# Attention start-up and load scheduling: group 0 stacks loaded in two halves, later loads moved, weight quantisation begun one batch later

A Trainium2 kernel in raw Bass, reviewed for correctness before it was run.

## The reference

~~~python
import numpy as np
import jax
import jax.numpy as jnp
def _softmax(x, axis=-1):
    return jax.nn.softmax(x, axis=axis)
def _gelu(x):
    return jax.nn.gelu(x, approximate=True)
def _silu(x):
    return jax.nn.silu(x)
def _sigmoid(x):
    return jax.nn.sigmoid(x)
def _layernorm(x, axis=-1, eps=1e-05):
    m = jnp.mean(x, axis=axis, keepdims=True)
    v = jnp.var(x, axis=axis, keepdims=True)
    return (x - m) / jnp.sqrt(v + eps)
def _scatter_add(tgt, idx, src, axis=0):
    return tgt.at[idx].add(src)
def _segment_sum(src, seg, n):
    return jax.ops.segment_sum(src, seg, n)
kernel_name = 'mk_seq_postln_d1_jaxref_r8_f0c93c'
def setup_inputs(seed: int=0):
    np.random.seed(seed)
    _w = jnp.asarray
    def _L0_attn_setup():
        import jax, jax.numpy as jnp
        import numpy as np
        D_MODEL = 256
        N_HEADS = 16
        HEAD_DIM = D_MODEL // N_HEADS
        B, T = (2, 256)
        key = jax.random.key(seed)
        ks = jax.random.split(key, 9)
        s = 0.02
        x = jax.random.normal(ks[0], (B, T, D_MODEL), dtype=jnp.float32)
        Wq = jax.random.normal(ks[1], (N_HEADS, D_MODEL, HEAD_DIM), dtype=jnp.float32) * s
        bq = jax.random.normal(ks[2], (N_HEADS, HEAD_DIM), dtype=jnp.float32) * s
        Wk = jax.random.normal(ks[3], (N_HEADS, D_MODEL, HEAD_DIM), dtype=jnp.float32) * s
        bk = jax.random.normal(ks[4], (N_HEADS, HEAD_DIM), dtype=jnp.float32) * s
        Wv = jax.random.normal(ks[5], (N_HEADS, D_MODEL, HEAD_DIM), dtype=jnp.float32) * s
        bv = jax.random.normal(ks[6], (N_HEADS, HEAD_DIM), dtype=jnp.float32) * s
        Wo = jax.random.normal(ks[7], (D_MODEL, D_MODEL), dtype=jnp.float32) * s
        bo = jax.random.normal(ks[8], (D_MODEL,), dtype=jnp.float32) * s
        return {'x': x, 'Wq': Wq, 'bq': bq, 'Wk': Wk, 'bk': bk, 'Wv': Wv, 'bv': bv, 'Wo': Wo, 'bo': bo}
    _L0_attn_in = _L0_attn_setup()
    def _L0_ffn_setup():
        import jax, jax.numpy as jnp
        import numpy as np
        B, S, H, I = (1, 64, 256, 768)
        def _quantized_matmul(x, w, scale):
            wq = w.astype(jnp.float8_e4m3fn).astype(x.dtype)
            y = jnp.einsum('bsi,io->bso', x, wq)
            return y * scale
        key = jax.random.key(seed)
        ks = jax.random.split(key, 7)
        return {'x': jax.random.normal(ks[0], (B, S, H), dtype=jnp.float32), 'gate_w': jax.random.normal(ks[1], (H, I), dtype=jnp.float32) * 0.02, 'up_w': jax.random.normal(ks[2], (H, I), dtype=jnp.float32) * 0.02, 'down_w': jax.random.normal(ks[3], (I, H), dtype=jnp.float32) * 0.02, 'gate_scale': jax.random.uniform(ks[4], (I,), dtype=jnp.float32, minval=0.5, maxval=1.5), 'up_scale': jax.random.uniform(ks[5], (I,), dtype=jnp.float32, minval=0.5, maxval=1.5), 'down_scale': jax.random.uniform(ks[6], (H,), dtype=jnp.float32, minval=0.5, maxval=1.5)}
    _L0_ffn_in = _L0_ffn_setup()
    _d = {'L0_attn_x': _L0_attn_in['x'], 'L0_attn_Wq': _L0_attn_in['Wq'], 'L0_attn_bq': _L0_attn_in['bq'], 'L0_attn_Wk': _L0_attn_in['Wk'], 'L0_attn_bk': _L0_attn_in['bk'], 'L0_attn_Wv': _L0_attn_in['Wv'], 'L0_attn_bv': _L0_attn_in['bv'], 'L0_attn_Wo': _L0_attn_in['Wo'], 'L0_attn_bo': _L0_attn_in['bo'], 'L0_ffn_gate_w': _L0_ffn_in['gate_w'], 'L0_ffn_up_w': _L0_ffn_in['up_w'], 'L0_ffn_down_w': _L0_ffn_in['down_w'], 'L0_ffn_gate_scale': _L0_ffn_in['gate_scale'], 'L0_ffn_up_scale': _L0_ffn_in['up_scale'], 'L0_ffn_down_scale': _L0_ffn_in['down_scale']}
    _x0 = _d['L0_attn_x']
    _d['L0_attn_x'] = jax.random.normal(jax.random.fold_in(jax.random.key(seed), 1), (8, 512, 256), dtype=_x0.dtype)
    del _x0
    return _d
def reference(L0_attn_x, L0_attn_Wq, L0_attn_bq, L0_attn_Wk, L0_attn_bk, L0_attn_Wv, L0_attn_bv, L0_attn_Wo, L0_attn_bo, L0_ffn_gate_w, L0_ffn_up_w, L0_ffn_down_w, L0_ffn_gate_scale, L0_ffn_up_scale, L0_ffn_down_scale):
    def _L0_attn_ref(x, Wq, bq, Wk, bk, Wv, bv, Wo, bo):
        import jax, jax.numpy as jnp
        import numpy as np
        D_MODEL = 256
        N_HEADS = 16
        HEAD_DIM = D_MODEL // N_HEADS
        B, T = (2, 256)
        Bn, Tn, C = x.shape
        H, _, D = Wq.shape
        scale = D ** (-0.5)
        q = jnp.einsum('btc,hcd->bhtd', x, Wq) + bq[None, :, None, :]
        k = jnp.einsum('btc,hcd->bhtd', x, Wk) + bk[None, :, None, :]
        v = jnp.einsum('btc,hcd->bhtd', x, Wv) + bv[None, :, None, :]
        scores = jnp.einsum('bhtd,bhsd->bhts', q, k) * scale
        neg = jnp.finfo(scores.dtype).min
        causal = jnp.triu(jnp.full((Tn, Tn), neg, dtype=scores.dtype), k=1)
        probs = jax.nn.softmax(scores + causal, axis=-1)
        y = jnp.einsum('bhts,bhsd->bhtd', probs, v)
        y = y.transpose(0, 2, 1, 3).reshape(Bn, Tn, H * D)
        return y @ Wo + bo
    def _L0_ffn_ref(x, gate_w, up_w, down_w, gate_scale, up_scale, down_scale):
        import jax, jax.numpy as jnp
        import numpy as np
        B, S, H, I = (1, 64, 256, 768)
        def _quantized_matmul(x, w, scale):
            wq = w.astype(jnp.float8_e4m3fn).astype(x.dtype)
            y = jnp.einsum('bsi,io->bso', x, wq)
            return y * scale
        gate = jax.nn.silu(_quantized_matmul(x, gate_w, gate_scale))
        up = _quantized_matmul(x, up_w, up_scale)
        fuse = gate * up
        return _quantized_matmul(fuse, down_w, down_scale)
    x = L0_attn_x
    x = _layernorm(x + _L0_attn_ref(x, L0_attn_Wq, L0_attn_bq, L0_attn_Wk, L0_attn_bk, L0_attn_Wv, L0_attn_bv, L0_attn_Wo, L0_attn_bo), axis=-1)
    x = _layernorm(x + _L0_ffn_ref(x, L0_ffn_gate_w, L0_ffn_up_w, L0_ffn_down_w, L0_ffn_gate_scale, L0_ffn_up_scale, L0_ffn_down_scale), axis=-1)
    return x
_drawn_inputs = setup_inputs
def setup_inputs(seed=0):
    import zlib
    import numpy as np
    out = dict(_drawn_inputs(seed))
    spreads = {}
    factors = {'L0_attn_Wq': 8.0,
     'L0_attn_bq': 8.0,
     'L0_attn_Wk': 8.0,
     'L0_attn_bk': 8.0,
     'L0_attn_Wv': 4.706,
     'L0_attn_bv': 8.0,
     'L0_attn_Wo': 4.076,
     'L0_attn_bo': 2.935,
     'L0_ffn_gate_scale': 5.308,
     'L0_ffn_up_scale': 6.17,
     'L0_ffn_down_scale': 5.974}
    for name, (base, spread) in spreads.items():
        noise = np.random.default_rng([zlib.crc32(name.encode()), seed]).standard_normal(out[name].shape)
        drawn = base * np.exp(spread * noise) if base else spread * noise
        out[name] = jnp.asarray(drawn.astype(out[name].dtype))
    for name, factor in factors.items():
        out[name] = (out[name] * factor).astype(out[name].dtype)
    return out
~~~

## The kernel before

This version passed the check below.

Parts that the change does not touch are left out, as marked.

~~~python
import concourse.bass as bass
from concourse import mybir
from concourse.alu_op_type import AluOpType as ALU
from contextlib import ExitStack
F32 = mybir.dt.float32
F32R = mybir.dt.float32r
BF16 = mybir.dt.bfloat16
FP8 = mybir.dt.float8e4
ACT = mybir.ActivationFunctionType
AX = mybir.AxisListType
def layer(nc, x, xT_in, wq, bq, wk, bk, wv, bv, wo, bo, gate_w, up_w, down_w, gate_s, up_s, down_s, out):
    B, T, C = x.shape
    D = 16
    H = C // D
    HG = 4
    G = H // HG
    P = 128
    TB = T // P
    KC = C // P
    I = gate_w.shape[1]
    IC = I // P
    SCALE = float(D) ** -0.5
    EPS = 1e-5
    NP = 6
    RM, RP = 2, 2 + NP * D
    MG = 5
    RA = RP + -(-P // MG)
    R0 = RP // 32 * 32
    HW = 32
    NCONST = 2
    NLATE = 5
    CONSTS = 8 + 2 * MG
    QC = KC * I // 4
    NQ = 3 * KC * I // QC
    QW = 8 * NQ // 3
    W = B * G
    NU = 10
    NM = 6
    q_scratch = nc.dram_tensor("q_scratch", (H * D, NP, T), BF16, kind="Internal").ap()
    k_scratch = nc.dram_tensor("k_scratch", (H * D, NP, T), BF16, kind="Internal").ap()
    m_scratch = nc.dram_tensor("m_scratch", (G, TB, RM, HG, P), BF16, kind="Internal").ap()
    ctx = ExitStack()
    with ctx:
        def sb(name, shape, dt=F32):
            return ctx.enter_context(nc.sbuf_tensor(name, shape, dt))
        def sem(name):
            return ctx.enter_context(nc.semaphore(name))
        ident = sb("ident", [P, P])
# ... lines 49 to 51 left out
        b_q, b_k = sb("b_q", [P, KC]), sb("b_k", [P, KC])
        b_v, b_o, s_down = sb("b_v", [P, C]), sb("b_o", [P, C]), sb("s_down", [P, C])
        s_gate, s_up = sb("s_gate", [P, IC]), sb("s_up", [P, IC])
        w_gate, w_up = sb("w_gate", [P, KC, I], F32R), sb("w_up", [P, KC, I], F32R)
        w_down = sb("w_down", [P, IC, C], F32R)
# ... lines 57 to 67 left out
        veps2, rstd2 = sb("veps2", [P, TB]), sb("rstd2", [P, TB])
        zero_rows = sb("zero_rows", [RM, T], BF16)
        warm, act_warm = sb("warm", [P, T], BF16), sb("act_warm", [P, TB])
        attention = ExitStack()
        place = [attention]
        names = iter(("xT", "part", "rest", "q_st", "k_st", "v_st", "nmax", "mpart", "mrow",
                      "probs", "yT", "rsum", "yn", "ynT",
                      "y_sum", "y_out", "hT_h", "hT_l", "sgate", "f_full", "f_h", "f_l"))
        def carve(cols, dt=F32):
            return place[0].enter_context(nc.sbuf_tensor(next(names), [P, cols], dt))[:, :]
        xT = carve(2 * KC * T).rearrange("p (z k t) -> p z k t", z=2, k=KC)
        part = carve(4 * 3 * T, BF16).rearrange("p (n a t) -> p n a t", n=4, a=3)
        rest = carve(2 * T).rearrange("p (z t) -> p z t", z=2)
        q_st = carve(H * T, BF16).rearrange("p (g h t) -> p g h t", g=G, h=HG)
        k_st = carve(H * T, BF16).rearrange("p (g h t) -> p g h t", g=G, h=HG)
        v_st = carve(2 * TB * H * HW).rearrange("p (z b h w) -> p z b h w", z=2, b=TB, h=H)
        nmax = carve(TB * HG).rearrange("p (b h) -> p b h", b=TB)
# ... lines 85 to 92 left out
        place[0] = ctx
        y_sum = carve(TB * C).rearrange("p (b c) -> p b c", b=TB)
        y_out = carve(TB * C).rearrange("p (b c) -> p b c", b=TB)
        hT_h, hT_l = (carve(2 * KC * T, F32R).rearrange("p (z k t) -> p z k t", z=2, k=KC) for _ in range(2))
        sgate = carve(3 * T).rearrange("p (z t) -> p z t", z=3)
        f_full = carve(3 * T).rearrange("p (z t) -> p z t", z=3)
        f_h, f_l = (carve(2 * IC * T, F32R).rearrange("p (z k t) -> p z k t", z=2, k=IC) for _ in range(2))
        ps = ctx.enter_context(nc.psum_tensor("ps", [P, 8, T], F32))
        MX, TM, YB, MB = 2, 5, 6, 7
        max_bf = ps[:, TM, :].bitcast(BF16)
        row_halves = [ps[0:RM, bank, :].bitcast(BF16) for bank in (0, YB)]
        GATE, UP, DOWN = (2, 3, 0), (4, 5, 1), 6
        LAST = (6, 7, 2, 4)
        resid_v = resid[:, :].rearrange("p (n b c) -> p n b c", n=B, b=TB)
        means_v = means[:, :].rearrange("p (n b) -> p n b", n=B)
        rstd_v = rstd[:, :].rearrange("p (n b) -> p n b", n=B)
        q_in, k_in, bias_in = sem("q_in"), sem("k_in"), sem("bias_in")
        const_in, late_in = sem("const_in"), sem("late_in")
        warm_ready, act_warmed, zeros_loaded = sem("warm_ready"), sem("act_warmed"), sem("zeros_loaded")
        pool_const = sem("pool_const")
        mask_filled, mask_filled_late = sem("mask_filled"), sem("mask_filled_late")
        dve_const = sem("dve_const")
        xT_loaded = [sem("xT_loaded0"), sem("xT_loaded1")]
        x_loaded = [sem("x_loaded0"), sem("x_loaded1")]
        qk_full, hi_ready = sem("qk_full"), sem("hi_ready")
        rest_ready = sem("rest_ready")
        mid_ready = [sem(f"mid_ready{k}") for k in range(4)]
        lo_ready = [sem(f"lo_ready{k}") for k in range(4)]
        part_stored = [sem(f"part_stored{k}") for k in range(4)]
        v_full, v_out = sem("v_full"), sem("v_out")
        stack_loaded = [sem(f"stack_loaded{g}") for g in range(G)]
        max_full, max_taken = sem("max_full"), sem("max_taken")
        mhi_ready, mpart_ready = sem("mhi_ready"), sem("mpart_ready")
        mT_full, mT_out = sem("mT_full"), sem("mT_out")
        rows_full, rows_out = sem("rows_full"), sem("rows_out")
        mrow_stored = [sem(f"mrow_stored{g}") for g in range(G)]
        mrow_loaded = [sem(f"mrow_loaded{g}") for g in range(G)]
        st_full, exp_done = sem("st_full"), sem("exp_done")
        masked = sem("masked")
        pv_done = sem("pv_done")
        yT_out = sem("yT_out")
        yt_full, sum_ready, yn_ready = sem("yt_full"), sem("sum_ready"), sem("yn_ready")
        ynT_full, ynT_out = sem("ynT_full"), sem("ynT_out")
        xb_ready = sem("xb_ready")
        o_full, o_out = sem("o_full"), sem("o_out")
        st1_ready, mom_ready = sem("st1_ready"), sem("mom_ready")
        mom_copied, veps_ready, rstd_ready = sem("mom_copied"), sem("veps_ready"), sem("rstd_ready")
        quant, w_loaded = sem("quant"), [sem(f"w_loaded{m}") for m in range(3)]
# ... lines 141 to 146 left out
        st2_ready, mom2_ready, y_ready = sem("st2_ready"), sem("mom2_ready"), sem("y_ready")
        stored = sem("stored")
        def wait(eng, s, value):
            if value > 0:
                eng.wait_ge(s, value)
        ONES = 1.0019378662109375
        def fill_mask(eng, stack, rows, g):
            return eng.tensor_copy(stack[R0:RA, g:g + 2].rearrange("p g h (b t) -> p (g h b) t", b=TB),
                                   rows[R0:RA, :].unsqueeze(1).to_broadcast([RA - R0, 2 * HG * TB, P]))
        block = ctx.enter_context(nc.Block())
        MAXIMA = ((3, (0, 1)), (2, (0, 1)), (3, (2, 3)), (2, (2, 3)), (1, (0, 1, 2, 3)), (0, (0, 1, 2, 3)))
        def max_cols(u, h):
            i, heads = MAXIMA[u]
            at = (h - heads[0]) * (T if i > 1 else P * (i + 1))
            return MX + 2 * (u % 2) + at // T, at % T
        def prob_cols(j, h):
            return ((h, 0), (HG + h, 0), (2 * HG + h // 2, 2 * P * (h % 2)), (HG + h, 3 * P))[j]
        def groups_done(n, t):
            return NU * (G * n + 2 * t + 2)
        def attention_over(eng):
            for s, count in [(st_full, NU * W), (max_full, NM * W), (pv_done, 2 * W), (mT_full, W),
                             (late_in, 16 * NLATE)]:
                eng.wait_ge(s, count)
            for k in range(4):
                eng.wait_ge(part_stored[k], 48 * B)
                eng.wait_ge(lo_ready[k], B)
                eng.wait_ge(mrow_stored[k], 16 * (B if k else B - 1))
        @block.sync
        def _(sp):
            def store_parts(n, k):
                dst = (q_scratch if k % 2 == 0 else k_scratch)[P * (k // 2):P * (k // 2) + P]
                for g in (2 * (k // 2), 2 * (k // 2) + 1):
                    wait(sp, stack_loaded[g], n * 48 - 16)
                sp.wait_ge(mid_ready[k], n + 1)
                if k % 2 == 0:
                    sp.dma_start(dst[:, 0:3, :], part[:, k, 0:1, :].to_broadcast([P, 3, T])).then_inc(part_stored[k], 16)
                    sp.dma_start(dst[:, 3:5, :], part[:, k, 1:2, :].to_broadcast([P, 2, T])).then_inc(part_stored[k], 16)
                    sp.wait_ge(lo_ready[k], n + 1)
                    sp.dma_start(dst[:, 5:6, :], part[:, k, 2:3, :]).then_inc(part_stored[k], 16)
                else:
                    sp.dma_start(dst[:, 3:5, :], part[:, k, 0:2, :]).then_inc(part_stored[k], 16)
                    sp.dma_start(dst[:, 5:6, :], part[:, k, 0:1, :]).then_inc(part_stored[k], 16)
                    sp.wait_ge(lo_ready[k], n + 1)
                    sp.dma_start(dst[:, 0:3, :], part[:, k, :, :]).then_inc(part_stored[k], 16)
            def load_stack(n, g):
                t = g // 2
                if n:
                    sp.wait_ge(st_full, NU * (G * (n - 1) + g + 1))
                sp.wait_ge(part_stored[2 * t], (n + 1) * 48)
                sp.wait_ge(part_stored[2 * t + 1], (n + 1) * 48)
                rows = slice(64 * g, 64 * g + 64)
                sp.dma_start(q_st[RM:RP, g], q_scratch[rows].rearrange("(h d) a t -> (d a) h t", d=D)).then_inc(stack_loaded[g], 16)
                sp.dma_start(k_st[RM:RP, g], k_scratch[rows].rearrange("(h d) a t -> (d a) h t", d=D)).then_inc(stack_loaded[g], 16)
                if n:
                    sp.dma_start(q_st[0:RM, g], zero_rows[:, :].unsqueeze(1).to_broadcast([RM, HG, T])).then_inc(stack_loaded[g], 16)
            def store_mrow(n, g):
                sp.wait_ge(mT_out, n * G + g + 1)
                sp.dma_start(m_scratch[g].rearrange("i a h p -> (i a h) p"), mrow[0:TB * RM * HG, :]).then_inc(mrow_stored[g], 16)
            def load_mrow(n, g):
                sp.wait_ge(mrow_stored[g], (n + 1 if g else n) * 16)
                sp.dma_start(q_st[0:RM, g].rearrange("a h (i p) -> a h i p", i=TB),
                             m_scratch[g].rearrange("i a h p -> a h i p")).then_inc(mrow_loaded[g], 16)
            def load_xT(n):
                wait(sp, v_full, 2 * (n - 1))
                wait(sp, qk_full, 4 * (n - 1))
                sp.dma_start(xT[:, n % 2], xT_in[n]).then_inc(xT_loaded[n % 2], 16)
            def load_x(n):
                sp.dma_start(resid_v[:, n], x[n].rearrange("(b p) c -> p b c", p=P)).then_inc(x_loaded[n % 2], 16)
            def load_raw(m):
                w, q = ((gate_w, KC), (up_w, KC), (down_w, IC))[m]
                sp.dma_start(w_raw[m][:].rearrange("p (k n) -> p k n", k=q),
                             w.rearrange("(k p) n -> p k n", p=P)).then_inc(w_loaded[m], 16)
            load_xT(0)
            for dst, src in ((b_q, bq), (b_k, bk)):
                sp.dma_start(dst[:], src).then_inc(bias_in, 16)
            sp.wait_ge(dve_const, 1)
            sp.dma_start(q_st[0:RM].rearrange("p g h t -> p (g h) t"),
                         zero_rows[:, :].unsqueeze(1).to_broadcast([RM, G * HG, T])).then_inc(zeros_loaded, 16)
            sp.dma_start(w_v[:], wv.rearrange("(k p) n -> p k n", p=P)).then_inc(const_in, 16)
            sp.dma_start(b_v[:], bv.partition_broadcast(P)).then_inc(const_in, 16)
            store_parts(0, 0)
            sp.wait_ge(lo_ready[1], 1)
            sp.dma_start(k_scratch[0:P, 0:3, :], part[:, 1, :, :]).then_inc(part_stored[1], 16)
            sp.wait_ge(mask_filled, 3)
            load_stack(0, 0)
            load_stack(0, 1)
            load_xT(1)
            store_parts(0, 2)
            store_parts(0, 3)
            sp.wait_ge(mask_filled, 4)
            load_stack(0, 2)
            for n in range(B):
                nxt = n + 1 < B
                load_stack(n, 3)
                store_mrow(n, 1)
                load_mrow(n, 1)
                if n == 0:
                    sp.dma_start(w_o[:], wo.rearrange("(k p) n -> p k n", p=P)).then_inc(late_in, 16)
                    for dst, src in ((b_o, bo), (s_down, down_s)):
                        sp.dma_start(dst[:], src.partition_broadcast(P)).then_inc(late_in, 16)
                    for dst, src in ((s_gate, gate_s), (s_up, up_s)):
                        sp.dma_start(dst[:], src).then_inc(late_in, 16)
                    load_x(0)
                    load_raw(0)
                if nxt:
                    load_x(n + 1)
                    store_parts(n + 1, 0)
                    store_parts(n + 1, 1)
                store_mrow(n, 2)
                load_mrow(n, 2)
                if nxt:
                    load_stack(n + 1, 0)
                    load_stack(n + 1, 1)
                if n in (1, 3):
                    load_raw((n + 1) // 2)
                store_mrow(n, 3)
                load_mrow(n, 3)
                if nxt:
                    store_parts(n + 1, 2)
                    store_parts(n + 1, 3)
                if n + 2 < B:
                    load_xT(n + 2)
                if nxt:
                    store_mrow(n + 1, 0)
                    load_mrow(n + 1, 0)
                    load_stack(n + 1, 2)
            for n in range(B - 1):
                sp.wait_ge(y_ready, (n + 1) * TB)
                sp.dma_start(out[n].rearrange("(b p) c -> p b c", p=P), y_out).then_inc(stored, 16)
            for v in range(2):
                sp.wait_ge(y_ready, (B - 1) * TB + 2 * v + 2)
                sp.dma_start(out[B - 1, 2 * P * v:2 * P * v + 2 * P].rearrange("(b p) c -> p b c", p=P),
                             y_out[:, 2 * v:2 * v + 2]).then_inc(stored, 16)
            sp.wait_ge(stored, 16 * (B + 1))
        @block.gpsimd
        def _(pool):
            pool.memset(mask_q[:], 0.0).then_inc(pool_const, 1)
            pool.memset(mask_k[:], 0.0).then_inc(pool_const, 1)
            pool.memset(ident_bf[:], 0.0).then_inc(pool_const, 1)
            pool.memset(ident[:], 0.0).then_inc(pool_const, 1)
            pool.memset(half[:], -0.5).then_inc(pool_const, 1)
            done = [5]
            def refill(tile, fill, compare, base, pattern, channel):
                pool.wait_ge(pool_const, done[0])
# ... lines 291 to 293 left out
            for a in range(MG):
                refill(mask_q[:], 2.0 ** (-24 * a), ALU.not_equal, MG * RP - a, [[1, P]], -MG)
            for e in range(MG):
                refill(mask_k[:], -2.0 ** (24 * e - 4), ALU.not_equal, MG * RP - e, [[1, P]], -MG)
            refill(mask_k[:], -2.0 ** (24 * MG - 4), ALU.is_ge, MG - 1 - MG * RP, [[-1, P]], MG)
            refill(ident_bf[:], 1.0, ALU.not_equal, 0, [[-1, P]], 1)
            refill(ident[:], 1.0, ALU.not_equal, 0, [[-1, P]], 1)
            assert done[0] == CONSTS
            pool.memset(k_st[0:RM, 2:G].rearrange("p g h t -> p (g h t)").bitcast(F32), ONES).then_inc(mask_filled_late, 1)
            def add_bias(n):
                pool.wait_ge(x_loaded[n % 2], (n // 2 + 1) * 16)
                if n == 0:
                    pool.wait_ge(late_in, 16 * NLATE)
                r = resid_v[:, n]
                pool.tensor_tensor(r, r, b_o[:].unsqueeze(1).to_broadcast([P, TB, C]), ALU.add).then_inc(xb_ready, 1)
            def lo_part(n, k):
                pool.wait_ge(mid_ready[k], n + 1)
# ... lines 311 to 353 left out
        def _(act):
            def hi_part(n, k, bank=MB):
                bias = (b_q if k % 2 == 0 else b_k)[:, k // 2:k // 2 + 1]
                wait(act, part_stored[k], n * 48)
                act.wait_ge(qk_full, n * 4 + k + 1)
                act.activation(part[:, k, 0, :], ps[:, bank, :], ACT.Identity, bias=bias).then_inc(hi_ready, 1)
            def mid_part(n, k, src=None):
                act.wait_ge(rest_ready, n * 4 + k + 1)
                act.activation(part[:, k, 1, :], rest[:, k % 2, :] if src is None else src, ACT.Copy).then_inc(mid_ready[k], 1)
            def empty_mT(w):
                act.wait_ge(mT_full, w + 1)
                v = w - 1
                wait(act, mrow_stored[v % G], (v // G + 1 if v % G else v // G) * 16)
                act.activation(mrow[0:TB * RM * HG, :], max_bf[0:TB * RM * HG, 0:P], ACT.Copy).then_inc(mT_out, 1)
            def empty_ynT(n, c, bank=TM):
                act.wait_ge(ynT_full, n * 2 + c + 1)
# ... lines 370 to 393 left out
            for m in (0, 1):
                mid_part(0, m, probs[:, m, :])
            dst = k_scratch[0:P]
            act.wait_ge(mid_ready[1], 1)
            act.dma_start(dst[:, 3:5, :], part[:, 1, 0:2, :]).then_inc(part_stored[1], 16)
            act.dma_start(dst[:, 5:6, :], part[:, 1, 0:1, :]).then_inc(part_stored[1], 16)
            for m in (2, 3):
                hi_part(0, m, MX + m)
            for m in (2, 3):
                mid_part(0, m, probs[:, m, :])
            act.wait_ge(rows_full, 1)
            act.activation(q_st[0:RM, 0, 0:2, :].rearrange("a h t -> a (h t)"), row_halves[0], ACT.Copy).then_inc(mT_out, 1)
            for n in range(B):
                for g in range(G):
# ... lines 408 to 413 left out
                    if last_n and g == 2:
                        for k in range(4):
                            act.wait_ge(part_stored[k], 48 * B)
                            act.wait_ge(lo_ready[k], B)
                    if last_n and g > 1:
# ... lines 419 to 438 left out
                    if g == 3:
                        empty_ynT(n, 0, MB if last_n else TM)
                    if split:
                        mid_part(n + 1, g + 1)
            empty_y(W - 1)
            attention_over(act)
            def silu(n, ic):
                act.wait_ge(gu_full, n * IC + ic + 1)
                wait(act, f_ready, n * IC + ic - 2)
                act.activation(sgate[:, ic % 3, :], ps[:, GATE[ic % 3], :], ACT.Silu, scale=s_gate[:, ic:ic + 1]).then_inc(sg_ready, 1)
            def f_hi(n, par, ic):
                act.wait_ge(f_ready, n * IC + ic + 1)
# ... lines 451 to 464 left out
        def _(dve):
            dve.memset(zero_rows[:], 0.0).then_inc(dve_const, 1)
            dve.memset(warm[:], 0.0).then_inc(warm_ready, 1)
            dve.memset(k_st[0:RM, 0:2].rearrange("p g h t -> p (g h t)").bitcast(F32), ONES).then_inc(dve_const, 1)
            dve.wait_ge(pool_const, 5 + MG)
            for g in (0, 2):
                fill_mask(dve, q_st, mask_q, g).then_inc(mask_filled, 1)
            def first_rest(k):
                dve.wait_ge(hi_ready, k + 1)
# ... lines 474 to 478 left out
            def rest_part(n, k):
                if n > 1 or k > 1:
                    dve.wait_ge(lo_ready[(k + 2) % 4], n if k < 2 else n + 1)
                dve.wait_ge(hi_ready, n * 4 + k + 1)
                dve.scalar_tensor_tensor(rest[:, k % 2, :], ps[:, MB, :], (b_q, b_k)[k % 2][:, k // 2:k // 2 + 1],
                                         part[:, k, 0, :], ALU.add, ALU.subtract).then_inc(rest_ready, 1)
            def quantize(q):
# ... lines 486 to 492 left out
                if step == 0:
                    d = dve.tensor_scalar(qa[:], w, 240.0, -240.0, ALU.min, ALU.max, saturate=False)
                elif step == 1:
                    d = dve.tensor_scalar(q_t[:], w, 0.5, 240.0, ALU.mult, ALU.min)
                elif step == 2:
                    d = dve.tensor_scalar(qb[:], q_t[:], -240.0, None, ALU.max, saturate=False)
                elif step == 3:
                    d = dve.scalar_tensor_tensor(q_d[:], qb[:], 2.0, qa[:], ALU.mult, ALU.subtract)
                elif step == 4:
                    d = dve.tensor_scalar(q_t[:], qb[:], 1.5e36, 0.0, ALU.mult, ALU.mult)
                elif step == 5:
                    d = dve.tensor_scalar(q_d[:], q_d[:], 1.5 * 2 ** 27, -1.5 * 2 ** 27, ALU.add, ALU.add)
                elif step == 6:
                    d = dve.tensor_tensor(q_t[:], q_t[:], qa[:], ALU.add)
                else:
                    d = dve.tensor_tensor(to, q_t[:], q_d[:], ALU.add)
                d.then_inc(quant, 1)
            def first_step(w):
                return 3 * (w - 2) + 3 * max(w + 2 - W, 0)
            def take_max(w, u):
                i, heads = MAXIMA[u]
                bank = MX + 2 * (u % 2)
                dve.wait_ge(max_full, NM * w + u + 1)
                if u == 0:
                    wait(dve, mpart_ready, w)
                if i > 1:
                    src = ps[:, bank:bank + 2, 0:P * (i + 1)]
                elif i == 1:
                    src = ps[:, bank:bank + 2, :].rearrange("p b (h t) -> p (b h) t", h=2)
                else:
                    src = ps[:, bank, :].rearrange("p (h t) -> p h t", h=HG)
                dve.tensor_reduce(nmax[:, i, heads[0]:heads[-1] + 1], src, AX.X, ALU.max, negate=True).then_inc(max_taken, 1)
            def split_max(w):
                dve.wait_ge(max_taken, NM * w + NM)
                wait(dve, mT_full, w)
                dve.tensor_copy(mpart[:, :, 0, :], nmax).then_inc(mhi_ready, 1)
# ... lines 529 to 575 left out
            for k in (0, 2):
# ... lines 577 to 580 left out
                dve.wait_ge(pool_const, 6 + 2 * MG)
                fill_mask(dve, k_st, mask_k, k).then_inc(mask_filled, 1)
            for z in range(2):
                dve.memset(v_st[:, z, :, :, D:HW], 0.0).then_inc(dve_const, 1)
                dve.wait_ge(dve_const, 2 * z + 3)
                dve.memset(v_st[:, z, :, :, D:D + 1], 1.0).then_inc(dve_const, 1)
            dve.wait_ge(const_in, 16 * NCONST)
            empty_v(0, 0, YB)
            empty_v(0, 1, MB)
            for w in range(2):
                for u in range(NM):
                    take_max(w, u)
                    if w and u == 0:
                        dve.wait_ge(mT_full, 1)
                        dve.tensor_copy(q_st[0:RM, 0, 2:4, :].rearrange("a h t -> a (h t)"), row_halves[1]).then_inc(rows_out, 1)
                split_max(w)
            for n in range(B):
                for g in range(G):
                    w = G * n + g
                    more, split, last_n = w + 2 < W, n + 1 < B and g in (0, 2), n == B - 1
                    if more:
                        take_max(w + 2, 0)
                    if w > 1:
                        quantize(first_step(w))
                    if split:
                        rest_part(n + 1, g)
                    if g == 1 and n:
                        empty_o(n - 1, 0)
                    if g == 3 and n + 1 < B:
                        empty_v(n + 1, 0)
                    if last_n and g == 2:
                        for k in range(4):
                            dve.wait_ge(part_stored[k], 48 * B)
                            dve.wait_ge(lo_ready[k], B)
                    if last_n and g > 1:
                        h_lo(g - 2, g - 2, 0, MB)
                    if g > 1 and n:
                        take_stats(n - 1, 2 * g - 4)
                        take_stats(n - 1, 2 * g - 3)
                    if more:
                        take_max(w + 2, 1)
                        take_max(w + 2, 2)
                    if last_n and g > 1:
                        h_lo(g - 2, g - 2, 1, MB)
                    if w:
                        normalize_y(w - 1)
                    if w > 1:
                        quantize(first_step(w) + 1)
                    if more:
                        take_max(w + 2, 3)
                    if g == 3 and n:
                        take_moments(n - 1)
                    if split:
                        rest_part(n + 1, g + 1)
                    if g == 1 and n:
                        empty_o(n - 1, 1)
                    if g == 3 and n + 1 < B:
                        empty_v(n + 1, 1)
                    if w > 1:
                        quantize(first_step(w) + 2)
                    if more:
                        take_max(w + 2, 4)
                        take_max(w + 2, 5)
                        split_max(w + 2)
                    else:
                        for q in range(3):
                            quantize(first_step(w) + 3 + q)
                    if last_n and g == 1:
                        norm_in(0)
                        norm_in(1)
            normalize_y(W - 1)
            attention_over(dve)
            def fuse(n, ic):
                dve.wait_ge(sg_ready, n * IC + ic + 1)
                wait(dve, flo_ready, n * IC + ic - 2)
                dve.scalar_tensor_tensor(f_full[:, ic % 3, :], ps[:, UP[ic % 3], :], s_up[:, ic:ic + 1],
                                         sgate[:, ic % 3, :], ALU.mult, ALU.mult).then_inc(f_ready, 1)
            def sum_out(n, v):
                dve.wait_ge(down_full, n * 2 + v + 1)
                if v == 0:
                    wait(dve, y_ready, n * TB)
                y = y_sum[:, 2 * v:2 * v + 2]
                if n + 1 < B:
                    down_v = ps[:, DOWN + v, :].rearrange("p (b c) -> p b c", b=2)
                else:
                    down_v = ps[:, LAST[2 * v]:LAST[2 * v + 1] + 1:LAST[2 * v + 1] - LAST[2 * v], 0:C]
                dve.tensor_tensor(y, down_v,
                                  s_down[:].unsqueeze(1).to_broadcast([P, 2, C]), ALU.mult).then_inc(down_out, 1)
                dve.wait_ge(down_out, n * 2 + v + 1)
                dve.tensor_tensor(y, y, resid_v[:, n, 2 * v:2 * v + 2], ALU.add).then_inc(ysum_ready, 1)
# ... lines 671 to 695 left out
            for n in range(B):
# ... lines 697 to 716 left out
                if nxt:
# ... lines 718 to 721 left out
                    fuse(n + 1, 5)
                else:
                    out_stats(n, 1)
                    out_moments(n)
                    norm_out(n)
        @block.tensor
        def _(pe):
            OUT = {"qk": (rest_ready, 4), "v": (v_out, 2), "ynT": (ynT_out, 2), "o": (o_out, 2), "hT": (hlo_ready, 2)}
# ... lines 730 to 736 left out
            def halves(half):
                return range(2) if half is None else (half,)
            def project_qk(n, k, half=None, bank=MB):
                if not half:
# ... lines 741 to 760 left out
            def transpose_max(w):
                pe.wait_ge(mpart_ready, w + 1)
                if w >= G and w % G in (1, 2):
                    pe.wait_ge(ynT_out, 2 * (w // G - 1) + w % G)
                pe.transpose(max_bf[0:TB * RM * HG, 0:P], mpart.rearrange("p i a h -> p (i a h)"), ident_bf[:]).then_inc(mT_full, 1)
            def first_rows():
                pe.wait_ge(mpart_ready, 1)
                for v in range(2):
                    for h in range(2):
                        for i in range(TB):
                            m = pe.transpose(row_halves[v][:, T * h + P * i:T * h + P * i + P], mpart[:, i, :, 2 * v + h], ident_bf[:])
                    m.then_inc(mT_full if v else rows_full, 1)
            def transpose_y(w):
                pe.wait_ge(yT_out, w + 1)
# ... lines 775 to 777 left out
            def transpose_yn(n, c, w=None):
                if w is None:
                    take_bank(n, "ynT", c)
                else:
                    pe.wait_ge(max_taken, NM * min(w + 2, W - 1) + 4)
                pe.wait_ge(yn_ready, n * 4 + 2 * c + 2)
                for tb in range(TB):
                    m = pe.transpose(ps[:, MB if w is None else TM, P * tb:P * tb + P], yn[:, tb, P * c:P * c + P], ident[:])
                m.then_inc(ynT_full, 1)
            def project_o(n, v, half=None):
                if not half:
                    take_bank(n, "o", v)
                    if n == 0:
                        pe.wait_ge(late_in, 16 * NLATE)
                    pe.wait_ge(ynT_out, (n + 1) * 2)
                project(half, v, ynT, w_o, o_full)
            def scores_max(w, u):
                i, heads = MAXIMA[u]
                g, q = w % G, slice(P * i, P * i + P)
                if u == 0:
                    if w == 2:
                        pe.wait_ge(mask_filled_late, 1)
                        pe.wait_ge(mask_filled, 4)
                    pe.wait_ge(stack_loaded[g], (w // G + 1) * 48 - 16)
                wait(pe, max_taken, NM * w + u - 1)
                if u == 1 and w > 1:
                    pe.wait_ge(mT_out, w)
                for h in heads:
                    bank, c0 = max_cols(u, h)
                    if i:
                        pe.matmul(ps[:, bank, c0:c0 + P * i], q_st[0:RP, g, h, q], k_st[0:RP, g, h, 0:P * i], start=True, stop=True)
                    m = pe.matmul(ps[:, bank, c0 + P * i:c0 + P * i + P], q_st[0:RA, g, h, q], k_st[0:RA, g, h, q], start=True, stop=True)
                m.then_inc(max_full, 1)
            def scores(w, u):
                g = w % G
                if w == 0 and u == 0:
                    pe.wait_ge(mT_out, 1)
                    pe.wait_ge(rows_out, 1)
                elif u == 0:
                    pe.wait_ge(mrow_loaded[g], (w // G + 1 if g else w // G) * 16)
                wait(pe, exp_done, NU * w + u - 1)
                if u < HG:
                    parts = ((u, 0, 0),)
                elif u < 2 * HG:
                    parts = ((u - HG, 1, 0), (u - HG, 3, 3 * P))
                else:
                    parts = ((2 * (u - 2 * HG), 2, 0), (2 * (u - 2 * HG) + 1, 2, 2 * P))
                for h, j, c0 in parts:
                    m = pe.matmul(ps[:, u % 2, c0:c0 + T - P * j], k_st[0:RP, g, h, P * j:P * j + P], q_st[0:RP, g, h, P * j:T],
                                  start=True, stop=True)
                m.then_inc(st_full, 1)
            def attend(w, j):
                g = w % G
                for h in range(HG):
                    u, c0 = prob_cols(j, h)
                    m = pe.matmul(ps[HW * h:HW * h + HW, YB, P * j:T], v_st[:, (w // G) % 2, j, HG * g + h, :],
                                  probs[:, u, c0:c0 + T - P * j], start=j == 0, stop=j == TB - 1)
                return m
            def attend_first(w):
                pe.wait_ge(masked, 4 * w + 1)
# ... lines 838 to 849 left out
            def first_hT(n, c):
                take_bank(n, "hT", c)
                pe.wait_ge(h_ready, (n + 1) * TB)
                transpose_h(n, c, MB)
            def keep_warm(count):
                for _ in range(count):
                    pe.matmul(ps[:, 1, :], warm[:, 0:P], warm[:], start=True, stop=True)
            pe.wait_ge(warm_ready, 1)
            keep_warm(10)
            pe.wait_ge(q_in, 16)
            project_qk(0, 0, None, MX)
            pe.wait_ge(k_in, 16)
            for k in range(1, 4):
                project_qk(0, k, None, MX + k)
            pe.wait_ge(const_in, 16 * NCONST)
            project_v(0, 0, None, YB)
            project_v(0, 1, None, MB)
            last[0] = (0, "v", 1)
            keep_warm(12)
            pe.wait_ge(pool_const, CONSTS)
            pe.wait_ge(dve_const, 6)
            pe.wait_ge(zeros_loaded, 16)
            pe.wait_ge(mask_filled, 3)
            pe.wait_ge(rest_ready, 4)
            for u in range(NM):
                scores_max(0, u)
                if u:
                    keep_warm(2)
            def work(n, g, i, half):
                if n + 1 < B and g in (0, 2):
                    project_qk(n + 1, g + i, half)
                elif n and g == 1:
                    project_o(n - 1, i, half)
                elif n + 1 < B and g == 3:
                    project_v(n + 1, i, half)
                elif n + 1 == B and g > 1 and half == 0:
# ... lines 886 to 888 left out
            scores_max(1, 1)
            keep_warm(2)
            scores_max(1, 2)
            scores(0, 0)
# ... lines 893 to 898 left out
            for n in range(B):
                for g in range(G):
# ... lines 901 to 936 left out
                    if g == 3:
                        transpose_yn(n, 0, w if n + 1 < B else None)
                    if more:
                        scores_max(w + 2, 5)
# ... lines 941 to 959 left out
            def down(n, par, nxt):
                wait(pe, down_out, n * 2)
                pe.wait_ge(hlo_ready, (n + 2) * 2 if nxt else B * 2)
                def one(tb, ic, o):
                    for f in (f_h, f_l):
                        m = pe.matmul(o, f[:, par, ic, P * tb:P * tb + P], w_down[:, ic, :],
                                      start=ic == 0 and f is f_h, stop=ic == IC - 1 and f is f_l)
                    return m
                if nxt:
                    for tb in range(TB):
# ... lines 970 to 973 left out
                        if tb % 2:
                            m.then_inc(down_full, 1)
                else:
                    for ic in range(IC):
                        pe.wait_ge(flo_ready, n * IC + ic + 1)
# ... lines 979 to 1011 left out
def kernel(**inputs):
# ... lines 1013 to 1028 left out
    args = [nc.dram_tensor("in_" + n, a[n].shape, mb.dt.from_np(a[n].dtype), kind="ExternalInput").ap() for n in names]
    out = nc.dram_tensor("out", a["attn_x"].shape, mb.dt.float32, kind="ExternalOutput").ap()
    layer(nc, *args, out)
    r = run(nc, [{"in_" + n: a[n] for n in names}], core_ids=[0])
    return r.results[0]["out"]
~~~

## The change

The change shortens the start of the attention phase. Group 0's first q and k stacks arrive in two-head halves, each with its own semaphore, so the first score maxima can begin after half of the data. Loads that are not needed early (residual input, the first two raw FFN weights, FFN scales) move later in the sync queue, and the scales get their own semaphore. Because the first two raw weights arrive later, the 96 vector-engine quantisation steps start at batch 1. They run three per group, and the remaining steps are packed into the last two groups.

~~~diff
--- before.py
+++ after.py
@@ -27,9 +27,9 @@
     RA = RP + -(-P // MG)
     R0 = RP // 32 * 32
     HW = 32
     NCONST = 2
-    NLATE = 5
+    NLATE, NSCALE = 2, 3
     CONSTS = 8 + 2 * MG
     QC = KC * I // 4
     NQ = 3 * KC * I // QC
     QW = 8 * NQ // 3
@@ -106,9 +106,9 @@
         resid_v = resid[:, :].rearrange("p (n b c) -> p n b c", n=B, b=TB)
         means_v = means[:, :].rearrange("p (n b) -> p n b", n=B)
         rstd_v = rstd[:, :].rearrange("p (n b) -> p n b", n=B)
         q_in, k_in, bias_in = sem("q_in"), sem("k_in"), sem("bias_in")
-        const_in, late_in = sem("const_in"), sem("late_in")
+        const_in, late_in, scales_in = sem("const_in"), sem("late_in"), sem("scales_in")
         warm_ready, act_warmed, zeros_loaded = sem("warm_ready"), sem("act_warmed"), sem("zeros_loaded")
         pool_const = sem("pool_const")
         mask_filled, mask_filled_late = sem("mask_filled"), sem("mask_filled_late")
         dve_const = sem("dve_const")
@@ -119,8 +119,9 @@
         mid_ready = [sem(f"mid_ready{k}") for k in range(4)]
         lo_ready = [sem(f"lo_ready{k}") for k in range(4)]
         part_stored = [sem(f"part_stored{k}") for k in range(4)]
         v_full, v_out = sem("v_full"), sem("v_out")
+        half_loaded = [sem("half_loaded0"), sem("half_loaded1")]
         stack_loaded = [sem(f"stack_loaded{g}") for g in range(G)]
         max_full, max_taken = sem("max_full"), sem("max_taken")
         mhi_ready, mpart_ready = sem("mhi_ready"), sem("mpart_ready")
         mT_full, mT_out = sem("mT_full"), sem("mT_out")
@@ -160,13 +161,15 @@
             at = (h - heads[0]) * (T if i > 1 else P * (i + 1))
             return MX + 2 * (u % 2) + at // T, at % T
         def prob_cols(j, h):
             return ((h, 0), (HG + h, 0), (2 * HG + h // 2, 2 * P * (h % 2)), (HG + h, 3 * P))[j]
+        def stack_count(n, g):
+            return 48 * (n + 1) - (16 if g else 48)
         def groups_done(n, t):
             return NU * (G * n + 2 * t + 2)
         def attention_over(eng):
             for s, count in [(st_full, NU * W), (max_full, NM * W), (pv_done, 2 * W), (mT_full, W),
-                             (late_in, 16 * NLATE)]:
+                             (late_in, 16 * NLATE), (scales_in, 16 * NSCALE)]:
                 eng.wait_ge(s, count)
             for k in range(4):
                 eng.wait_ge(part_stored[k], 48 * B)
                 eng.wait_ge(lo_ready[k], B)
@@ -175,9 +178,12 @@
         def _(sp):
             def store_parts(n, k):
                 dst = (q_scratch if k % 2 == 0 else k_scratch)[P * (k // 2):P * (k // 2) + P]
                 for g in (2 * (k // 2), 2 * (k // 2) + 1):
-                    wait(sp, stack_loaded[g], n * 48 - 16)
+                    wait(sp, stack_loaded[g], stack_count(n - 1, g))
+                    if n and g == 0:
+                        for v in range(2):
+                            sp.wait_ge(half_loaded[v], 32)
                 sp.wait_ge(mid_ready[k], n + 1)
                 if k % 2 == 0:
                     sp.dma_start(dst[:, 0:3, :], part[:, k, 0:1, :].to_broadcast([P, 3, T])).then_inc(part_stored[k], 16)
                     sp.dma_start(dst[:, 3:5, :], part[:, k, 1:2, :].to_broadcast([P, 2, T])).then_inc(part_stored[k], 16)
@@ -227,9 +233,14 @@
             store_parts(0, 0)
             sp.wait_ge(lo_ready[1], 1)
             sp.dma_start(k_scratch[0:P, 0:3, :], part[:, 1, :, :]).then_inc(part_stored[1], 16)
             sp.wait_ge(mask_filled, 3)
-            load_stack(0, 0)
+            for k in range(2):
+                sp.wait_ge(part_stored[k], 48)
+            for v in range(2):
+                rows, heads = slice(32 * v, 32 * v + 32), slice(2 * v, 2 * v + 2)
+                sp.dma_start(q_st[RM:RP, 0, heads], q_scratch[rows].rearrange("(h d) a t -> (d a) h t", d=D)).then_inc(half_loaded[v], 16)
+                sp.dma_start(k_st[RM:RP, 0, heads], k_scratch[rows].rearrange("(h d) a t -> (d a) h t", d=D)).then_inc(half_loaded[v], 16)
             load_stack(0, 1)
             load_xT(1)
             store_parts(0, 2)
             store_parts(0, 3)
@@ -241,25 +252,19 @@
                 store_mrow(n, 1)
                 load_mrow(n, 1)
                 if n == 0:
                     sp.dma_start(w_o[:], wo.rearrange("(k p) n -> p k n", p=P)).then_inc(late_in, 16)
-                    for dst, src in ((b_o, bo), (s_down, down_s)):
-                        sp.dma_start(dst[:], src.partition_broadcast(P)).then_inc(late_in, 16)
-                    for dst, src in ((s_gate, gate_s), (s_up, up_s)):
-                        sp.dma_start(dst[:], src).then_inc(late_in, 16)
-                    load_x(0)
-                    load_raw(0)
-                if nxt:
-                    load_x(n + 1)
+                    sp.dma_start(b_o[:], bo.partition_broadcast(P)).then_inc(late_in, 16)
+                if nxt:
                     store_parts(n + 1, 0)
                     store_parts(n + 1, 1)
                 store_mrow(n, 2)
                 load_mrow(n, 2)
                 if nxt:
                     load_stack(n + 1, 0)
                     load_stack(n + 1, 1)
-                if n in (1, 3):
-                    load_raw((n + 1) // 2)
+                if n == 0:
+                    load_x(0)
                 store_mrow(n, 3)
                 load_mrow(n, 3)
                 if nxt:
                     store_parts(n + 1, 2)
@@ -269,8 +274,15 @@
                 if nxt:
                     store_mrow(n + 1, 0)
                     load_mrow(n + 1, 0)
                     load_stack(n + 1, 2)
+                    load_x(n + 1)
+                if n < 3:
+                    load_raw(n)
+                if n == 1:
+                    sp.dma_start(s_down[:], down_s.partition_broadcast(P)).then_inc(scales_in, 16)
+                    for dst, src in ((s_gate, gate_s), (s_up, up_s)):
+                        sp.dma_start(dst[:], src).then_inc(scales_in, 16)
             for n in range(B - 1):
                 sp.wait_ge(y_ready, (n + 1) * TB)
                 sp.dma_start(out[n].rearrange("(b p) c -> p b c", p=P), y_out).then_inc(stored, 16)
             for v in range(2):
@@ -507,9 +519,9 @@
                 else:
                     d = dve.tensor_tensor(to, q_t[:], q_d[:], ALU.add)
                 d.then_inc(quant, 1)
             def first_step(w):
-                return 3 * (w - 2) + 3 * max(w + 2 - W, 0)
+                return 3 * (w - G) + 6 * max(w + 1 - W, 0)
             def take_max(w, u):
                 i, heads = MAXIMA[u]
                 bank = MX + 2 * (u % 2)
                 dve.wait_ge(max_full, NM * w + u + 1)
@@ -599,9 +611,9 @@
                     w = G * n + g
                     more, split, last_n = w + 2 < W, n + 1 < B and g in (0, 2), n == B - 1
                     if more:
                         take_max(w + 2, 0)
-                    if w > 1:
+                    if n:
                         quantize(first_step(w))
                     if split:
                         rest_part(n + 1, g)
                     if g == 1 and n:
@@ -623,9 +635,9 @@
                     if last_n and g > 1:
                         h_lo(g - 2, g - 2, 1, MB)
                     if w:
                         normalize_y(w - 1)
-                    if w > 1:
+                    if n:
                         quantize(first_step(w) + 1)
                     if more:
                         take_max(w + 2, 3)
                     if g == 3 and n:
@@ -635,16 +647,16 @@
                     if g == 1 and n:
                         empty_o(n - 1, 1)
                     if g == 3 and n + 1 < B:
                         empty_v(n + 1, 1)
-                    if w > 1:
+                    if n:
                         quantize(first_step(w) + 2)
                     if more:
                         take_max(w + 2, 4)
                         take_max(w + 2, 5)
                         split_max(w + 2)
                     else:
-                        for q in range(3):
+                        for q in range(6):
                             quantize(first_step(w) + 3 + q)
                     if last_n and g == 1:
                         norm_in(0)
                         norm_in(1)
@@ -797,9 +809,12 @@
                 if u == 0:
                     if w == 2:
                         pe.wait_ge(mask_filled_late, 1)
                         pe.wait_ge(mask_filled, 4)
-                    pe.wait_ge(stack_loaded[g], (w // G + 1) * 48 - 16)
+                    if w:
+                        wait(pe, stack_loaded[g], stack_count(w // G, g))
+                if w == 0 and u in (0, 2):
+                    pe.wait_ge(half_loaded[u // 2], 32)
                 wait(pe, max_taken, NM * w + u - 1)
                 if u == 1 and w > 1:
                     pe.wait_ge(mT_out, w)
                 for h in heads:
@@ -864,9 +879,9 @@
             pe.wait_ge(const_in, 16 * NCONST)
             project_v(0, 0, None, YB)
             project_v(0, 1, None, MB)
             last[0] = (0, "v", 1)
-            keep_warm(12)
+            keep_warm(20)
             pe.wait_ge(pool_const, CONSTS)
             pe.wait_ge(dve_const, 6)
             pe.wait_ge(zeros_loaded, 16)
             pe.wait_ge(mask_filled, 3)
~~~

## The check

The check is the build for the chip, then a run in the instruction-level simulator with its race detector on. The run must end, and the outputs must be finite and agree with the reference within bounds. The ways it can end:

A. it passes
B. a data race: two accesses to the same memory (SBUF, PSUM or DRAM) that nothing orders, a PSUM bank conflict among them
C. a semaphore race: a wait that different increments can meet, or an increment or clear that is not ordered with a wait and can change what the wait sees
D. deadlock or hang: instructions wait on each other for ever, whether the build finds the cycle, the simulator stops, or the run times out
E. NaN or inf turns up in an output or on the way
F. wrong values: finite, but they differ from the reference by more than the check allows
G. a read of memory that was never written or still holds another tile's data, or an access out of bounds
H. the build refuses the kernel: no space, an operand or instruction that the hardware rules do not allow, or a check of the builder such as low-precision accumulation
I. the chip stops the program with an error

## The review, before the run

Sizes: B=8, G=4, W=32, NU=10, NM=6, NQ=12, QW=32. Quantisation is 8 steps × 12 chunks = 96 steps, q = 0..95.

**Half stacks, safe.**
- Each `half_loaded[v]` receives two DMAs, 32 in total. PE waits for 32 at `u in (0, 2)`. By `MAXIMA`, units 0 and 1 touch heads 0-1, and heads 2-3 first appear at unit 2.
- The loads still follow `mask_filled >= 3` and both `part_stored[k] >= 48`. For k=1 that is two ACT DMAs plus one SP DMA.
- `q_scratch` and `k_scratch` are rewritten in `store_parts(1, 0/1)` only after both halves reach 32.

**`stack_count`, safe.** Group 0 gets 0, 48, 96…; the other groups get 32, 80, 128…. The formula gives 48n and 48n+32. The reload in `load_stack(1, 0)` follows `st_full >= 10`, which is after PE's reads.

**`late_in` and `scales_in`, safe.** `w_o` and `b_o` give 32; the three scale loads give 48. `add_bias` and `project_o` need only the first pair. ACT and DVE use the scales after `attention_over`.

**`load_x`, probably safe.** Each batch has its own slice of `resid`. `load_x(n+2)` follows `store_parts(n+2, …)`, which needs Pool's `lo_part`, in order behind `add_bias(n)`. The Pool loop is not shown, so a small deadlock risk remains around `load_x(0)`.

**`load_raw`.** It runs at n = 0, 1, 2 with no wait. This is safe if the three `w_raw` buffers are distinct; their declaration is not shown.

**`keep_warm(20)`, safe.** It only adds writes to PSUM bank 1 before the scores.

**Quantisation steps, the least trusted place.** The new code is `return 3 * (w - G) + 6 * max(w + 1 - W, 0)`. The largest w is 31, so `w + 1 - W` is at most 0 and the second term never acts.
- w = 4..29 runs q = 0..77, three per group.
- w = 30 has `more` false. It starts at 78 and runs 78..80, then six more, 81..86.
- w = 31 should start at 87. It starts at 3·27 = 81 and runs 81..89.

Steps 81..86 run twice and 90..95 never run. The old term `w + 2 - W` gave 1 at w = 31, so it was correct. There are still 96 calls and 96 increments of `quant`, so a consumer waiting for 96 would not hang.

Two consequences follow.

First, ordering. The body of `quantize` is partly hidden, but the steps chain through the single buffers `qa`, `qb`, `q_t` and `q_d`. They are evidently ordered by a wait on `quant` for value q.
- At the end of w = 30, step 86 issues `dve.tensor_tensor(q_t[:], q_t[:], qa[:], ALU.add)`. Its increment makes `quant` 87.
- The next DVE instruction is the repeated step 81, `dve.tensor_scalar(q_t[:], w, 0.5, 240.0, …)`. It needs only `quant >= 81`, which was met earlier.
- Nothing then orders the two writes of `q_t`. The repeated 82 reads `q_t` with an equally stale wait, and so on to 89.

The kernel treats same-engine hazards as needing a wait. Examples are `dve.wait_ge(dve_const, 2 * z + 3)` between two memsets and `dve.wait_ge(down_out, …)` in `sum_out`. The Trainium skill's VectorE page also says the pipeline drain does not make same-engine read-after-write safe.

Second, data. Chunk 11 gets only its steps 0 and 1 (q = 88, 89). Its final write to `to` is missing, so the last 384 columns per partition of `w_down` (half of ic 4, all of ic 5) are never written. `down` multiplies by them, and ic 5 feeds every output column. This comes after the unordered `q_t` accesses at w = 31, so the race should be reported first.

Chances: A 3%, B 74%, C 3%, D 3%, E 10%, F 2%, G 4%, H 1%, I 0%.

Forecast: B

## The result

The version failed with a data race.

~~~text
RaceCondition: Single-core race (core 0)
WRITE(q_t) without proper synchronization with prior op WRITE(q_t) which is DVE instruction #553, but this WRITE is only synchronized with DVE instructions through #552.
Prior Instruction I-3909 : DVE TensorTensor wait:S[quant]>=86 out=[dt.float32@q_t_set:[[384, 128], [1, 384]]] in=[dt.float32@q_t_set:[[384, 128], [1, 384]], dt.float8e4@qa_set:[[384, 128], [1, 384]]] op=AluOpType.add  update:S[quant]++1
Current Instruction I-3911 : DVE TensorScalarPtr wait:S[quant]>=81 out=[dt.float32@q_t_set:[[384, 128], [1, 384]]] in=[dt.float32@w_raw2_set+768:[[1536, 128], [1, 384]], 0.5, 240] op0=AluOpType.mult reverse0=False op1=AluOpType.min reverse1=False apply_transpose=False is_tensor_scalar_addr=False is_scalar_tensor_tensor=False is_tensor_tensor_scan=False negate_second_output=False  update:S[quant]++1
~~~

## The repair

A later version passed the same check. Against the failing version:

~~~diff
--- before.py
+++ after.py
@@ -514,19 +514,19 @@
                     d = dve.tensor_scalar(q_t[:], qb[:], 1.5e36, 0.0, ALU.mult, ALU.mult)
                 elif step == 5:
                     d = dve.tensor_scalar(q_d[:], q_d[:], 1.5 * 2 ** 27, -1.5 * 2 ** 27, ALU.add, ALU.add)
                 elif step == 6:
                     d = dve.tensor_tensor(q_t[:], q_t[:], qa[:], ALU.add)
                 else:
                     d = dve.tensor_tensor(to, q_t[:], q_d[:], ALU.add)
                 d.then_inc(quant, 1)
             def first_step(w):
-                return 3 * (w - G) + 6 * max(w + 1 - W, 0)
+                return 3 * (w - G) + 6 * max(w + 2 - W, 0)
             def take_max(w, u):
                 i, heads = MAXIMA[u]
                 bank = MX + 2 * (u % 2)
                 dve.wait_ge(max_full, NM * w + u + 1)
                 if u == 0:
                     wait(dve, mpart_ready, w)
                 if i > 1:
                     src = ps[:, bank:bank + 2, 0:P * (i + 1)]
                 elif i == 1:
~~~

## Why

The fault is in the vector engine's quantisation schedule. The change replaced the start index by `return 3 * (w - G) + 6 * max(w + 1 - W, 0)` and widened the final burst to `for q in range(6):`. W is 32, so the largest w is 31. There `w + 1 - W` is 0, and the second term never acts.

The burst of six sits in the `else` of `more`, where `more` is `w + 2 < W`. It therefore runs after w = 30 and after w = 31. Group 31 must start beyond the six steps that group 30 ran in its burst.

| Group | Start | Steps in the loop | Steps in the burst |
|---|---|---|---|
| w = 29 | 75 | 75..77 | none |
| w = 30 | 78 | 78..80 | 81..86 |
| w = 31 as written | 81 | 81..83 | 84..89 |
| w = 31 as needed | 87 | 87..89 | 90..95 |

The tool's message matches this count. The prior instruction waits on `S[quant]>=86`. It is a TensorTensor add from `q_t` and `qa` into `q_t`. That is step 86 % 8 = 6, the last of group 30's burst.

The current instruction waits on `S[quant]>=81`. It reads `w_raw2_set+768` with 0.5 and 240. That is step 81 % 8 = 1 of chunk 10, the third chunk of 384 columns in the down matrix. At w = 31 `more` and `split` are false, so `quantize(first_step(w))` is the first call of the trip.

Both instructions in the message wait for `quant` to reach their own index, and the other steps evidently do the same, though that line of `quantize` is left out above. In the intended order that wait means every earlier step has completed. When step 81 runs again, the value 81 had already been reached, so the wait does not cover step 86. The tool says the new write is synchronised only through #552, while step 86's write is #553. A likely reading is that #552 is step 85, which step 86's own wait had already covered.

The total number of calls is still 28 × 3 + 2 × 6 = 96. A consumer that counts to 96 would not notice. Steps 90..95 never run, so chunk 11 stops after its second step and is never written out.

The repair changes one expression, `max(w + 1 - W, 0)` to `max(w + 2 - W, 0)`. At w = 31 the term is 1, the start is 81 + 6 = 87, and the steps are 87..95. Every index from 0 to 95 then runs once, in order, and each wait covers the step before it. This cures the cause: it restores both the order and the missing steps, and adds no wait to quiet the checker. The version before had the same `w + 2 - W`, with a factor of 3 for its burst of three.

The repair leaves the half stacks, `stack_count`, `scales_in`, the moved loads and `keep_warm(20)` as they were, and that version passed. They have no part in this failure.

The evidence does not settle what the failing version's outputs would have been, because the run stopped at the race. The lines that compute `to` and the consumer's exact wait are among those left out above.

## On a chip

Yes, most likely: steps 90..95 never run, so as far as the printed code shows the last 384 columns per partition of the down weights keep whatever SBUF held, and `down` multiplies by them. The stale waits add a second hazard, since the repeated step 86 and step 87 run back to back on `q_t` and the Trainium skill's VectorE page reports stale same-engine reads measured on trn2 without a semaphore. Neither was run on a chip.

## The review in hindsight

The review was right, down to the pair of instructions. The deciding step was evaluating the new term at the last trip: "The largest w is 31, so `w + 1 - W` is at most 0 and the second term never acts." It then listed the index ranges for w = 30 and w = 31 and found 81..86 twice and 90..95 never.

It also noticed that the count of 96 increments survives, which rules out a hang at a consumer waiting for 96. It then asked which symptom would come first. It took the wait inside `quantize` from the pattern of the surrounding code, since that body is partly left out. The tool's `wait:S[quant]>=86` and `wait:S[quant]>=81` confirm it. The read of the unwritten columns of `w_down` that it expected later in the run was never reached, so that part remains not run.

## What to carry to other kernels

When work is spread over loop trips by a closed-form start index, tabulate the first and last index of every trip near the end and check that the ranges join without overlap or gap. A correct total of calls and increments proves neither. When the burst on the final trips is resized, recheck on which trip the correction term first becomes non-zero. A wait on a counter for a step's own index relies on the indices running in sequence; a repeated index finds its wait already met and can leave scratch buffers unordered.
